# A change to a kernel

A Trainium2 kernel in raw Bass. Each change is traced through the code before it is run; then its result is given, and at the end why.

## The inputs

From the reference program:

~~~python
kernel_name = 'mk_xattn_ffn_d1_seqx_r4_2b3bef'
~~~

The reference program's inputs, by name, type and shape:

~~~text
x: float32 [8, 512, 512]
ctx_2048: float32 [8, 1601, 512]
L0_xattn_wq: float32 [512, 512]
L0_xattn_bq: float32 [512]
L0_xattn_wkv: float32 [1024, 512]
L0_xattn_bkv: float32 [1024]
L0_xattn_wp: float32 [512, 512]
L0_xattn_bp: float32 [512]
L0_ffn_w_gate: float32 [512, 8]
L0_ffn_wi_0: float32 [8, 512, 256]
L0_ffn_wi_1: float32 [8, 512, 256]
L0_ffn_wo: float32 [8, 256, 512]
~~~

## The kernel

This version passes the check below. Parts that the changes do not touch are left out, as marked.

~~~python
import itertools
from contextlib import ExitStack, contextmanager
import concourse.bass as bass
from concourse import mybir
F32 = mybir.dt.float32
F16 = mybir.dt.float16
BF16 = mybir.dt.bfloat16
I32 = mybir.dt.int32
U32 = mybir.dt.uint32
ALU = mybir.AluOpType
ACT = mybir.ActivationFunctionType
AX = mybir.AxisListType
P = 128
B, N, C = 8, 512, 512
M = 1601
H, DH = 16, 32
E, TOPK, FF = 8, 2, 256
CC = C // P
QT = N // P
HB = P // DH
NBLK = H // HB
# ... lines 22 to 32 left out
        def sem(name):
            sems.append(held.enter_context(nc.semaphore(name)))
            return sems[-1]
# ... lines 36 to 42 left out
        self.eng, self.sem, self.n = eng, sem, 0
# ... lines 44 to 80 left out
TERMS = 3
GROUP = 2
GROUPS = -(-KT // GROUP)
SLOTS = HB * GROUPS
UNITS = B * NBLK
LAST = UNITS * SLOTS
LAG = 3
NP = 4
KEY_CUTS = [0, 512, 896, 1280, M]
RANGE_TILES = [range(KEY_CUTS[r] // P, -(-KEY_CUTS[r + 1] // P)) for r in range(4)]
STACK_CUTS = [0, KEY_CUTS[3], M]
LATE_GROUP = KEY_CUTS[3] // (GROUP * P)
JOB_ORDER = [("k", 0), ("k", 1), ("v", 0), ("k", 2), ("v", 1), ("k", 3), ("v", 2), ("v", 3)]
FIRST_ORDER = [("k", 0), ("k", 1), ("k", 2), ("v", 0), ("v", 1), ("k", 3), ("v", 2), ("v", 3)]
FIRST_JOBS = [28, 31, 34, 37, 39, 43, 45, 47]
FIRST_QUERIES = [29, 36, 38, 40]
FIRST_CONTEXT = [10, 16, 26, 40]
NRAW = 4
BANKS = 3
SUM_LOW, SUM_HIGH = 0.5, float(2 ** 20)
OUT_HIGH = 1e30
TT = B * N // P
TILES = (B * N * TOPK + E * (P - 1)) // P
assert B * N * TOPK % P == 0
def group_tiles(g):
    return range(GROUP * g, min(GROUP * g + GROUP, KT))
def rows_of(kt):
    return P if kt < KT - 1 else TAIL
def steps_of(job):
    kind, _, r = job
    width = KEY_CUTS[r + 1] - KEY_CUTS[r] if kind == "k" else P
    return [width] * (TERMS * CC * (1 if kind == "k" else len(RANGE_TILES[r])))
OUT_SLOTS = dict(load=-6, bias=-2, round=0, ints=3, turn=6, stats=22)
OUT_SLOTS_END = dict(load=0, bias=4, round=0, ints=1, turn=2, stats=8)
NORM_SLOTS = dict(centre=0, high=1, low=2, xn_turn=7, xn_store=6)
NORM_SLOTS_END = dict(centre=0, high=1, low=2, xn_turn=3, xn_store=3)
QUANT_SLOTS = dict(q_round=0, q_ints=3, q_turn=6)
QUANT_SLOTS_FIRST = dict(q_round=0, q_ints=1, q_turn=2)
FOLLOWS = {
    "gate": dict(logits=1), "project": dict(y=1, x2=2, x2_store=8), "turn": dict(turned=1, project=4),
    "xn_turn": dict(xn_copy=1, gate=4), "q_turn": dict(q_turned=1), "q_project": dict(q_u=1, q_high=4, q_low=5, q_store=8),
    "wp_turn": dict(wp_copy=1), "wp_row": dict(wp_spread=1),
}
FOLLOWS_END = {
    "gate": dict(logits=1), "project": dict(y=1, x2=2, x2_store=3), "turn": dict(turned=1, project=2),
    "xn_turn": dict(xn_copy=1, gate=2), "q_turn": dict(q_turned=1), "q_project": dict(q_u=1, q_high=2, q_low=3, q_store=5),
    "wp_turn": dict(wp_copy=1), "wp_row": dict(wp_spread=1),
}
FIRST, END = -64, LAST + 48
class Plan:
    def __init__(self):
        self.table = {}
        for b in range(B):
            main = b > 0
            at = NBLK * (b - 1) * SLOTS if main else FIRST
# ... lines 136 to 149 stand in the diff
                self.put("q_project", b, kb, at + (82 + 6 * kb if main else FIRST_QUERIES[kb]))
            at = NBLK * (b + 1) * SLOTS
            main = b + 1 < B
            self.put("scales", b, 0, at + (26 if main else 10))
            self.put("aggregate", b, 0, at + (88 if main else 29))
            self.put("norm", b, 0, at + (88 if main else 29))
            for m in range(QT):
                self.put("amax", b, m, at + (18 + 2 * m if main else 6 + m))
                for name, d in (OUT_SLOTS if main else OUT_SLOTS_END).items():
                    self.put(name, b, m, at + d + (28 + 12 * m if main else 11 + 3 * m))
                for name, d in (NORM_SLOTS if main else NORM_SLOTS_END).items():
# ... lines 161 to 167 stand in the diff
        self.end = {}
        for u in range(UNITS):
            new = [(kind, u, r) for kind, r in (JOB_ORDER if u else FIRST_ORDER)]
            if u == 0:
                for job in new:
                    at = FIRST + FIRST_JOBS[new.index(job)]
                    slices.setdefault(at, []).extend((job, m) for m in range(len(steps_of(job))))
                    self.end[job] = at
                continue
            at = (u - 1) * SLOTS
            load = [len(group_tiles(s % GROUPS)) for s in range(SLOTS)]
            total = sum(sum(steps_of(job)) for job in new)
            slot_end = [sum(load[:s + 1]) * total / sum(load) for s in range(SLOTS)]
            spent = 0
            for job in new:
                for m, step in enumerate(steps_of(job)):
                    spent += step
                    s = at + min(sum(e < spent - 0.5 for e in slot_end), SLOTS - 1)
                    slices.setdefault(s, []).append((job, m))
                self.end[job] = s
        for job, s in self.end.items():
            self.put(job[0] + "_ends", job[1], job[2], s + 1)
            if job[0] == "k" and job[2] >= 2:
                self.put("stack", job[1], job[2] - 2, s + 3)
        for v in range(UNITS):
            self.put("normalise", v, 0, (v + 1) * SLOTS + (16 if v % NBLK == 2 else 5))
            self.put("queries", v, 0, (v - 1) * SLOTS + 16 if v else FIRST + 35)
        for name, x in (("small", 5), ("wq_scale", 11), ("wq_ints", 19), ("wq_turn", 20), ("wq_copy", 27), ("sx_turn", 21),
                        ("sx_copy", 26), ("kv_high_k", 17), ("kv_low_k", 25), ("kv_high_v", 30), ("kv_low_v", 33),
                        ("wp_scale", 48), ("wp_ints", 50), ("wp_row", 50)):
            self.put(name, 0, 0, FIRST + x)
        for half in range(2):
            self.put("wp_turn", 0, half, FIRST + 52 + half)
        self.work, self.bank, self.turn, self.finish = {}, {}, {}, {}
        free_from, count = [FIRST] * BANKS, [0] * BANKS
        waiting, alone_until = [], FIRST
        def start(job, until):
            n = min(range(BANKS), key=lambda n: free_from[n])
            self.bank[job], self.turn[job] = n, count[n]
            count[n] += 1
            free_from[n] = until
        for s in range(FIRST, END):
            inside = 0 <= s < LAST
            for job, m in slices.get(s, []):
                if m == 0:
                    assert min(free_from) <= s, (job, s)
                    start(job, self.end[job] + (3 if inside else 2))
                self.work.setdefault(s, []).append((job, m))
                if m == len(steps_of(job)) - 1:
                    self.finish[job] = len(self.finish) + 1
            for kind in FOLLOWS:
                waiting += [(kind, b, m) for b, m in self.at(kind, s)]
            while waiting and min(free_from) <= s and (not inside or alone_until <= s):
                job = waiting.pop(0)
                start(job, s + (4 if inside else 2))
                alone_until = s + 4
                self.finish[job] = len(self.finish) + 1
                self.work.setdefault(s, []).append((job, None))
                for name, d in (FOLLOWS if inside else FOLLOWS_END)[job[0]].items():
                    self.put(name, job[1], job[2], s + d)
        assert not waiting
    def put(self, name, b, m, s):
        assert FIRST <= s < END, (name, b, m, s)
        self.table.setdefault((name, s), []).append((b, m))
    def at(self, name, s):
        return self.table.get((name, s), [])
def attention_pass(nc, k, t):
    plan = Plan()
    with phase(nc) as (block, sem):
        scores, shifted, lows, used = (sem("a_" + x) for x in ("scores", "exp", "lows", "used"))
        projected, highs = sem("a_projected"), sem("a_highs")
        free = [sem(f"a_free{n}") for n in range(BANKS)]
        keys_in = [[sem(f"a_keys_in{h}{n}") for n in range(2)] for h in range(2)]
        queries_in = [sem(f"a_queries_in{n}") for n in range(2)]
        ctx_in = [sem(f"a_ctx_in{n}") for n in range(NRAW)]
        ctx_high, ctx_split = sem("a_ctx_high"), sem("a_ctx_split")
        out_copied, inverted, out_step, out_ready, dve_step = (
            sem("a_" + x) for x in ("out_copied", "inverted", "out_step", "out_ready", "dve_step"))
        x_in = [sem(f"a_x_in{n}") for n in range(2)]
        measured, q_measured, padded = sem("a_measured"), sem("a_q_measured"), sem("a_padded")
        rounded, o_ints, biased, x2_ready, rooted, centred, xn_high, xn_low = (
            sem("a_" + x) for x in ("rounded", "o_ints", "biased", "x2_ready", "rooted", "centred", "xn_high", "xn_low"))
        x2_out = [sem(f"a_x2_out{m}") for m in range(QT)]
        xn_out = [sem(f"a_xn_out{n}") for n in range(2)]
        q_in, q_rooted, q_centred, q_scaled, q_rounded, q_ints, q_high, q_low, sx_out, sx_in = (
            sem("a_" + x) for x in ("q_in", "q_rooted", "q_centred", "q_scaled", "q_rounded", "q_ints", "q_high",
                                    "q_low", "sx_out", "sx_in"))
        q_out = [sem(f"a_q_out{n}") for n in range(2)]
        scaled = sem("a_scaled")
        first_split = sem("a_first_split")
        first_in, first_keys = [sem(f"a_first_in{n}") for n in range(CC)], sem("a_first_keys")
        biases_in, rows_in, biases, gate_high, kv_in, kv_high, kv_low = (
            sem("a_" + x) for x in ("biases_in", "rows_in", "biases", "gate_high", "kv_in", "kv_high", "kv_low"))
# ... lines 261 to 266 stand in the diff
        w_q = [[t["p_low"][2 * n + half][:, :].bitcast(BF16).rearrange("p (t c) -> p t c", t=2) for half in range(2)]
               for n in range(2)]
        wq_ps = t["ps_s"][0][:, :].bitcast(BF16).rearrange("p (c o) -> p c o", c=CC)
        def high_of(kind, u, r):
            return 8 * u + (JOB_ORDER if u else FIRST_ORDER).index((kind, r)) + 1
        def wait_matmuls(eng, job):
            eng.wait_ge(projected, plan.finish[job])
        def wait_freed(eng, job):
            eng.wait_ge(free[plan.bank[job]], plan.turn[job] + 1)
        def freed(job):
            return free[plan.bank[job]]
        def bank(job):
            return t["ps_p"][plan.bank[job]]
        def token_rows(a, b, m):
            return a[(b * QT + m) * P:(b * QT + m + 1) * P, :]
        def wait_split(eng, count):
            if count <= CC:
                eng.wait_ge(first_split, count)
            else:
                eng.wait_ge(ctx_split, count - CC)
        def load_context(eng, b, n, landed):
            p = b * 4 * CC + n
            r, c = n // CC, n % CC
            a, e = KEY_CUTS[r], KEY_CUTS[r + 1]
            if p >= NRAW:
                wait_split(eng, p - NRAW + 1)
            eng.dma_start(t["ctx_raw"][p % NRAW][:, 0:e - a],
                          t["ctx_t"][b, c * P:(c + 1) * P, a:e]).then_inc(landed[p % NRAW], 16)
        def stack_keys(eng, u, h, heads, landed):
            wait_freed(eng, ("k", u, 2 + h))
            a, e = STACK_CUTS[h], STACK_CUTS[h + 1]
            for j in heads:
                for s in range(TERMS):
                    eng.dma_start(t["k_stack"][u % 2][s * DH:(s + 1) * DH, j, a:e],
                                  t["k_parts"][j * DH:(j + 1) * DH, s % 2, a:e]).then_inc(landed, 16)
        def wait_keys(eng, u, h):
            by_pool = TERMS * HB // 2 if u % 2 == 0 and h == 0 else 0
            eng.wait_ge(keys_in[h][u % 2], 16 * (TERMS * HB * (u // 2 + 1) - by_pool))
            if u == 0 and h == 0:
                eng.wait_ge(first_keys, 16 * by_pool)
        def context_low(eng, b, n):
            r, c = n // CC, n % CC
            a, e = KEY_CUTS[r], KEY_CUTS[r + 1]
            p = b * 4 * CC + n
            eng.wait_ge(ctx_high, p + 1)
            eng.tensor_tensor(t["ctx"][:, 1, c, a:e], t["ctx_raw"][p % NRAW][:, 0:e - a], t["ctx"][:, 0, c, a:e],
                              ALU.subtract).then_inc(ctx_split if p >= CC else first_split, 1)
        @block.sync
        def _(sp):
            def load_queries(v):
                sp.wait_ge(q_out[v % 2], 32 * (v // 2 + 1))
                if v >= 2:
                    sp.wait_ge(scores, SLOTS * (v - 1))
                b, kb = v // NBLK, v % NBLK
                for s in range(TERMS):
                    sp.dma_start(t["q_stack"][v % 2][s * DH:(s + 1) * DH, :, :],
                                 t["q_t"][1 if s == 2 else 0, kb, :, b * N:(b + 1) * N]
                                 .rearrange("(j d) n -> d j n", d=DH)).then_inc(queries_in[v % 2], 16)
            for s in range(FIRST, END):
                for b, _ in plan.at("q_load", s):
                    if b >= 1:
                        for n in range(2):
                            sp.wait_ge(q_out[n], 32 * (NBLK // 2) * b)
                    sp.dma_start(t["xm"][:, :, :],
                                 t["x"][b * N:(b + 1) * N, :].rearrange("(t p) c -> p t c", p=P)).then_inc(q_in, 16)
                    if b == 0:
                        sp.dma_start(wq_raw[:, :, :], t["wq"].rearrange("(t p) c -> p t c", p=P)).then_inc(wq_in, 16)
# ... lines 334 to 347 stand in the diff
                    sp.wait_ge(q_scaled, 2 * b + 1)
                    with nc.allow_non_contiguous_dma(reason="one scale for each token"):
                        sp.dma_start(t["sx"][b * N:(b + 1) * N].rearrange("(t p) -> p t", p=P),
                                     t["q_scale"][:, :]).then_inc(sx_out, 16)
                for b, _ in plan.at("sx_load", s):
                    sp.wait_ge(sx_out, 16 * b)
                    wait_freed(sp, ("q_project", b - 1, NBLK - 1))
                    sp.dma_start(t["sx_row"][:, :],
                                 t["sx"][b * N:(b + 1) * N][None, :].to_broadcast([P, N])).then_inc(sx_in, 16)
                for b, kb in plan.at("q_store", s):
                    i = b * NBLK + kb
                    sp.wait_ge(q_low, i + 1)
                    sp.dma_start(t["q_t"][:, kb, :, b * N:(b + 1) * N].rearrange("s p n -> p s n"),
                                 t["q_parts"][i % 2][:, :, :]).then_inc(q_out[i % 2], 16)
                    sp.dma_start(t["q_full"][kb, :, b * N:(b + 1) * N], t["xm"][:, kb, :]).then_inc(q_out[i % 2], 16)
                for b, m in plan.at("load", s):
                    i = b * QT + m
                    if i >= 2:
                        sp.wait_ge(x2_ready, i - 1)
                    else:
                        wait_freed(sp, ("wp_row", 0, 0))
                    sp.dma_start(t["x_in"][i % 2][:, :], token_rows(t["x"], b, m)).then_inc(x_in[i % 2], 16)
                for b, m in plan.at("x2_store", s):
                    sp.wait_ge(x2_ready, b * QT + m + 1)
                    sp.dma_start(token_rows(t["x2"], b, m), t["o_full"][b % 2][:, m, :]).then_inc(x2_out[m], 16)
                for b, m in plan.at("xn_store", s):
                    i = b * QT + m
                    sp.wait_ge(xn_low, i + 1)
                    sp.dma_start(token_rows(t["xn"], b, m),
                                 t["xn_parts"][i % 2][:, :, :].rearrange("p s c -> p (s c)").bitcast(F32)).then_inc(xn_out[i % 2], 16)
            for n in range(2):
                sp.wait_ge(xn_out[n], 16 * B * QT // 2)
        @block.tensor
        def _(pe):
            def do_scores(s):
                v, j, g = s // SLOTS, s % SLOTS // GROUPS, s % GROUPS
                if s >= 2:
                    pe.wait_ge(shifted, s - 1)
                if s % SLOTS == 0:
                    wait_keys(pe, v, 0)
                    pe.wait_ge(queries_in[v % 2], 16 * TERMS * (v // 2 + 1))
                if s % SLOTS == LATE_GROUP:
                    wait_keys(pe, v, 1)
                for n, kt in enumerate(group_tiles(g)):
                    r = rows_of(kt)
                    mm = pe.matmul(t["ps_s"][s % 2][0:r, n * N:(n + 1) * N],
                                   t["k_stack"][v % 2][0:TERMS * DH, j, kt * P:kt * P + r],
                                   t["q_stack"][v % 2][0:TERMS * DH, j, :], start=True, stop=True)
                mm.then_inc(scores, 1)
            def begin(job):
                if plan.turn[job] >= 1:
                    pe.wait_ge(freed(job), plan.turn[job])
            def project_keys(job, m):
                _, u, r = job
                c, term = m // TERMS, m % TERMS
                w_part, x_part = (0, 0, 1)[term], (0, 1, 0)[term]
                c0, a, e = u % NBLK * P, KEY_CUTS[r], KEY_CUTS[r + 1]
                if m == 0:
# ... lines 406 to 408 left out
                    wait_split(pe, CC * (4 * (u // NBLK) + r + 1))
# ... lines 410 to 413 left out
            def project_values(job, m):
# ... lines 415 to 417 left out
                c0 = C + u % NBLK * P
# ... lines 419 to 446 left out
            def turn_normed(job):
# ... lines 448 to 452 left out
                for part in range(2):
                    for c in range(CC):
                        at = (part * CC + c) * P
                        mm = pe.transpose(ps[:, at:at + P], t["xn_parts"][i % 2][:, part, c * P:(c + 1) * P],
                                          k["id16"][:, :])
                mm.then_inc(projected, 1)
            def project_gate(job):
# ... lines 460 to 462 left out
                for part in range(2):
                    for c in range(CC):
                        mm = pe.matmul(bank(job)[:, 0:2 * E], t["xn_t"][(b * QT + m) % 2][:, part, c, :], t["gate"][:, c, :],
                                       start=(part == 0 and c == 0), stop=(part == 1 and c == CC - 1))
# ... lines 467 to 485 left out
            def do_values(s):
                v, j, g = s // SLOTS, s % SLOTS // GROUPS, s % GROUPS
# ... lines 488 to 492 left out
                for n, kt in enumerate(group_tiles(g)):
# ... lines 494 to 497 left out
                    for low, part in enumerate((p_high, t["p_low"][s % NP])):
                        for q in range(QT):
                            mm = pe.matmul(t["ps_o"][:, q * VC:(q + 1) * VC],
                                           part[0:r, n * N + q * P:n * N + (q + 1) * P], val,
# ... lines 502 to 522 left out
            for s in range(FIRST, END):
# ... lines 524 to 555 left out
                    elif job[0] == "wp_row":
                        spread_wp(job)
                    else:
                        project_queries(job)
                if LAG <= s < LAST + LAG:
                    do_values(s - LAG)
        @block.scalar
        def _(act):
            def exponentials(s):
                g = s % GROUPS
                tiles = group_tiles(g)
                r = rows_of(tiles[-1])
                act.wait_ge(scores, s + 1)
                if s == 0:
                    act.wait_ge(kv_low, 2 * CC)
                if s >= NP:
                    act.wait_ge(used, s - NP + 1)
                act.activation(t["p"][s % NP][0:r, 0:len(tiles) * N], t["ps_s"][s % 2][0:r, 0:len(tiles) * N],
                               ACT.Exp, scale=float(DH) ** -0.5 / WSCALE).then_inc(shifted, 1)
            def keys_high(u, r):
                a, e = KEY_CUTS[r], KEY_CUTS[r + 1]
                wait_matmuls(act, ("k", u, r))
                if u == 0 and r == 0:
                    act.wait_ge(biases, 1)
                if u >= 1 and r == 0:
                    wait_keys(act, u - 1, 0)
                if u >= 1 and r == 3:
                    wait_keys(act, u - 1, 1)
                act.activation(t["k_parts"][:, 0, a:e], bank(("k", u, r))[:, 0:e - a], ACT.Identity,
                               bias=t["bk"][:, u % NBLK:u % NBLK + 1]).then_inc(highs, 1)
            def values_high(u, r):
                tiles = RANGE_TILES[r]
                wait_matmuls(act, ("v", u, r))
                if u >= 2 and r == 0:
                    act.wait_ge(used, SLOTS * (u - 1))
                act.copy(t["v"][u % 2][:, tiles[0]:tiles[-1] + 1, :, :].rearrange("p t h c -> p (t h) c")[:, :, 0:DH],
                         bank(("v", u, r))[:, 0:len(tiles) * P].rearrange("p (t d) -> p t d", d=DH)).then_inc(highs, 1)
            def copy_out(head):
                v, j = head // HB, head % HB
                act.wait_ge(used, GROUPS * (head + 1))
                if j == 0 and v >= 2:
                    act.wait_ge(out_ready, v - 1)
                act.copy(t["o_sums"][v % 2][:, j, :, :],
                         t["ps_o"][:, 0:QT * VC].rearrange("p (q c) -> p q c", q=QT)).then_inc(out_copied, 1)
            def context_high(b, n):
                p = b * 4 * CC + n
                r, c = n // CC, n % CC
                a, e = KEY_CUTS[r], KEY_CUTS[r + 1]
                if p < CC:
                    act.wait_ge(first_in[p], 16)
                else:
                    act.wait_ge(ctx_in[p % NRAW], 16 * (p // NRAW))
                if b >= 1 and c == 0:
                    wait_matmuls(act, ("v", NBLK * b - 1, r))
# ... lines 610 to 616 stand in the diff
                act.wait_ge(rounded, 1)
                for half in range(2):
                    act.activation(w_q[n][half][:, :, :], raw[:, 2 * half:2 * half + 2, :], ACT.Identity,
                                   bias=t["unround"][:, 0:1]).then_inc(ints, 1)
            with nc.allow_non_contiguous_dma(reason="one bias for each partition"):
                act.dma_start(t["bk"][:, :], t["bkv"][0:C].rearrange("(k p) -> p k", p=P)).then_inc(biases_in, 16)
                act.dma_start(t["bq"][:, :], t["bq_in"].rearrange("(k p) -> p k", p=P)).then_inc(biases_in, 16)
            act.dma_start(t["gate_raw"][:, :, :], t["w_gate"].rearrange("(c p) e -> p c e", p=P)).then_inc(rows_in, 16)
            act.dma_start(t["bv_row"][:, :], t["bkv"][C:2 * C][None, :].to_broadcast([P, C])).then_inc(rows_in, 16)
            act.dma_start(t["bp_row"][:, :], t["bp"][None, :].to_broadcast([P, C])).then_inc(rows_in, 16)
            for s in range(FIRST, END):
                for _ in plan.at("kv_high_k", s):
                    split_high(0)
                for _ in plan.at("kv_high_v", s):
                    split_high(1)
                for _ in plan.at("wq_ints", s):
                    weight_ints(0, wq_raw, wq_rounded, wq_ints)
                for _ in plan.at("wp_ints", s):
                    weight_ints(1, wp_raw, wp_rounded, wp_ints)
                if s > LAG and (s - LAG) % GROUPS == 0 and s <= LAST + LAG:
                    copy_out((s - LAG) // GROUPS - 1)
                if 0 <= s < LAST:
                    exponentials(s)
                for u, r in plan.at("k_ends", s):
                    keys_high(u, r)
                for u, r in plan.at("v_ends", s):
                    values_high(u, r)
                for b, n in plan.at("context", s):
                    context_high(b, n)
                for b, m in plan.at("q_centre", s):
                    act.wait_ge(q_rooted, b + 1)
                    act.activation(t["xm"][:, m, :], t["xm"][:, m, :], ACT.Identity,
                                   bias=t["q_nmean"][:, m:m + 1]).then_inc(q_centred, 1)
                for b, m in plan.at("q_round", s):
                    act.wait_ge(q_scaled, 2 * b + 2)
                    act.activation(t["xm"][:, m, :], t["xm"][:, m, :], ACT.Identity, bias=t["toround"][:, 0:1],
                                   scale=t["q_mul"][:, m:m + 1]).then_inc(q_rounded, 1)
                for b, m in plan.at("q_ints", s):
                    i = b * QT + m
                    act.wait_ge(q_rounded, i + 1)
                    if i >= 1:
                        wait_matmuls(act, ("q_turn", (i - 1) // QT, (i - 1) % QT))
                    act.activation(t["xq"][:, :], t["xm"][:, m, :], ACT.Identity,
                                   bias=t["unround"][:, 0:1]).then_inc(q_ints, 1)
                for b, m in plan.at("q_turned", s):
                    job = ("q_turn", b, m)
                    wait_matmuls(act, job)
                    if b >= 1 and m == 0:
                        wait_matmuls(act, ("q_project", b - 1, NBLK - 1))
                    act.copy(t["xq_t"][:, :, m * P:(m + 1) * P],
                             bank(job)[:, :].bitcast(BF16)[:, 0:C].rearrange("p (c n) -> p c n", c=CC)).then_inc(freed(job), 1)
                for b, kb in plan.at("q_high", s):
                    i = b * NBLK + kb
                    wait_freed(act, ("q_project", b, kb))
# ... lines 671 to 715 left out
        def _(dve):
# ... lines 717 to 725 left out
            def keys_low(u, r):
# ... lines 727 to 729 left out
                dve.scalar_tensor_tensor(out=t["k_parts"][:, 1, a:e], in0=bank(job)[:, 0:e - a],
                                         scalar=t["bk"][:, u % NBLK:u % NBLK + 1], in1=t["k_parts"][:, 0, a:e],
# ... lines 732 to 769 left out
            def split_low(part):
                for c in range(CC):
                    a, e = part * C, (part + 1) * C
                    dve.wait_ge(kv_high, part * CC + c + 1)
# ... lines 774 to 777 left out
            for s in range(FIRST, END):
# ... lines 779 to 818 left out
                if s > LAG + 2 and (s - LAG - 2) % SLOTS == 0 and s <= LAST + LAG + 2:
                    invert((s - LAG - 2) // SLOTS - 1)
# ... lines 821 to 835 left out
                for b, m in plan.at("q_amax", s):
                    dve.wait_ge(q_centred, b * QT + m + 1)
                    done(dve.tensor_reduce(t["q_amax"][:, m:m + 1], t["xm"][:, m, :], AX.X, ALU.max,
                                           apply_absolute_value=True))
                for b, _ in plan.at("q_scales", s):
# ... lines 841 to 844 left out
                    done(dve.tensor_tensor(t["tmp"][:, :], t["q_amax"][:, :], t["q_rstd"][:, :], ALU.mult))
# ... lines 846 to 865 left out
                for b, kb in plan.at("q_low", s):
                    i = b * NBLK + kb
# ... lines 868 to 871 left out
                for b, m in plan.at("amax", s):
                    dve.wait_ge(out_ready, NBLK * (b + 1))
# ... lines 874 to 883 left out
                    wait_matmuls(dve, job)
                    dve.scalar_tensor_tensor(out=t["o_full"][b % 2][:, m, :], in0=bank(job)[:, :],
                                             scalar=t["so"][:, m:m + 1], in1=t["sp_row"][:, :], op0=ALU.mult,
                                             op1=ALU.mult).then_inc(freed(job), 1)
                for b, m in plan.at("stats", s):
                    dve.wait_ge(x2_ready, b * QT + m + 1)
                    done(dve.bn_stats(t["st"][:, QT + m, :], t["o_full"][b % 2][:, m, :]))
                for b, _ in plan.at("aggregate", s):
                    mv = t["moments"][:, b * QT:(b + 1) * QT, :]
                    for m in range(QT):
                        last = dve.bn_aggr(mv[:, m, :], t["st"][:, QT + m, :])
                    done(last)
                    if b >= 1:
                        dve.wait_ge(xn_high, b * QT)
                    guess_inverse(mv[:, :, 1], t["var"][:, :], t["rstd"][:, :]).then_inc(measured, 1)
                for b, m in plan.at("low", s):
                    i = b * QT + m
                    dve.wait_ge(rooted, b + 1)
                    dve.wait_ge(xn_high, i + 1)
                    dve.scalar_tensor_tensor(out=t["xn_parts"][i % 2][:, 1, :], in0=t["o_full"][b % 2][:, m, :],
                                             scalar=t["rstd"][:, m:m + 1], in1=t["xn_parts"][i % 2][:, 0, :],
                                             op0=ALU.mult, op1=ALU.subtract).then_inc(xn_low, 1)
                for b, m in plan.at("logits", s):
                    job = ("gate", b, m)
                    wait_matmuls(dve, job)
                    dve.tensor_reduce(t["logits"][:, b * QT + m, :],
                                      bank(job)[:, 0:2 * E].rearrange("p (two e) -> p e two", two=2), AX.X,
                                      ALU.add).then_inc(freed(job), 1)
        @block.gpsimd
        def _(pool):
            out_done = Steps(pool, out_step)
            def normalise(v):
                b, kb = v // NBLK, v % NBLK
                sums, out = t["o_sums"][v % 2], t["o_full"][b % 2][:, :, kb * P:(kb + 1) * P]
                heads = out.rearrange("p q (j d) -> p j q d", d=DH)
                pool.wait_ge(out_copied, HB * (v + 1))
                if kb == 0 and b >= 2:
                    pool.wait_ge(xn_low, QT * (b - 1))
                out_done(pool.tensor_tensor(heads, sums[:, :, :, 0:DH], sums[:, :, :, DH:2 * DH], ALU.add))
                pool.wait_ge(inverted, v + 1)
                out_done(pool.tensor_tensor(heads, heads, t["o_inv"][:, v, :, :, None].to_broadcast([P, HB, QT, DH]),
                                            ALU.mult))
                pool.tensor_tensor(out, out, t["bv_row"][:, None, kb * P:(kb + 1) * P].to_broadcast([P, QT, P]),
                                   ALU.add).then_inc(out_ready, 1)
            def inverse_std(v, rstd):
                r = t["rstd_tmp"][:, :]
                for n in range(3):
                    out_done(pool.tensor_tensor(r, rstd, rstd, ALU.mult))
                    out_done(pool.tensor_tensor(r, r, v, ALU.mult))
                    out_done(pool.tensor_scalar(r, r, -0.5, 1.5, ALU.mult, ALU.add))
                    last = pool.tensor_tensor(rstd, rstd, r, ALU.mult)
                    if n < 2:
                        out_done(last)
                return last
            for s in range(FIRST, END):
# ... lines 939 to 952 stand in the diff
                        pool.wait_ge(q_centred, b * QT)
                        pool.wait_ge(q_scaled, 2 * b)
                    out_done(pool.tensor_scalar(t["q_nmean"][:, :], t["q_mv"][:, :, 0], -1.0, None, ALU.mult))
                    inverse_std(t["q_var"][:, :], t["q_rstd"][:, :]).then_inc(q_rooted, 1)
                for b, _ in plan.at("norm", s):
                    mv = t["moments"][:, b * QT:(b + 1) * QT, :]
                    pool.wait_ge(measured, b + 1)
                    if b >= 1:
                        pool.wait_ge(xn_low, b * QT)
                    out_done(pool.tensor_scalar(t["nmean"][:, :], mv[:, :, 0], -1.0, None, ALU.mult))
                    inverse_std(t["var"][:, :], t["rstd"][:, :]).then_inc(rooted, 1)
                for v, _ in plan.at("normalise", s):
                    normalise(v)
                for b, m in plan.at("bias", s):
                    i = b * QT + m
                    pool.wait_ge(x_in[i % 2], 16 * (i // 2 + 1))
                    pool.tensor_tensor(t["x_in"][i % 2][:, :], t["x_in"][i % 2][:, :], t["bp_row"][:, :],
                                       ALU.add).then_inc(biased, 1)
                for b, m in plan.at("x2", s):
                    i = b * QT + m
                    wait_freed(pool, ("project", b, m))
                    pool.wait_ge(biased, i + 1)
                    pool.tensor_tensor(t["o_full"][b % 2][:, m, :], t["o_full"][b % 2][:, m, :], t["x_in"][i % 2][:, :],
                                       ALU.add).then_inc(x2_ready, 1)
def attention(nc, k, t):
    with ExitStack() as held:
        sb = lambda name, shape, dt=F32: sbuf(nc, held, "a_" + name, shape, dt)
        t = dict(t)
        t["ctx"] = sb("ctx", [P, 2, CC, KT * P], F16)
        t["ctx_raw"] = [sb(f"ctx_raw{n}", [P, 512]) for n in range(NRAW)]
        t["v"] = [sb(f"v{n}", [P, KT, HB, VC], F16) for n in range(2)]
        t["k_stack"] = [sb(f"k_stack{n}", [TERMS * DH, HB, M], F16) for n in range(2)]
        t["k_parts"] = sb("k_parts", [P, 2, M], F16)
        t["p"] = [sb(f"p{n}", [P, GROUP * N]) for n in range(NP)]
        t["p_low"] = [sb(f"p_low{n}", [P, GROUP * N], F16) for n in range(NP)]
        t["q_stack"] = [sb(f"q_stack{n}", [TERMS * DH, HB, N], F16) for n in range(2)]
        t["o_sums"] = [sb(f"o_sums{n}", [P, HB, QT, VC]) for n in range(2)]
        t["o_full"] = [sb(f"o_full{n}", [P, QT, C]) for n in range(2)]
        t["oq"], t["oq_t"] = sb("oq", [P, C], BF16), sb("oq_t", [P, CC, P], BF16)
        t["x_in"] = [sb(f"x_in{n}", [P, C]) for n in range(2)]
        t["xn_parts"] = [sb(f"xn_parts{n}", [P, 2, C], F16) for n in range(2)]
        t["xn_t"] = [sb(f"xn_t{n}", [P, 2, CC, P], F16) for n in range(2)]
        t["xm"], t["xq"], t["xq_t"] = sb("xm", [P, QT, C]), sb("xq", [P, C], BF16), sb("xq_t", [P, CC, N], BF16)
        t["q_parts"] = [sb(f"q_parts{n}", [P, 2, N], F16) for n in range(2)]
        t["sx_row"], t["unround"] = sb("sx_row", [P, N]), sb("unround", [P, 1])
        t["toround"] = sb("toround", [P, 1])
        t["gate_raw"] = sb("gate_raw", [P, CC, E])
        t["w_amax"], t["w_scale"], t["w_inv"] = (sb(n, [P, 2, CC]) for n in ("w_amax", "w_scale", "w_inv"))
        t["st"], t["q_mv"] = sb("st", [P, 2 * QT, 6]), sb("q_mv", [P, QT, 2])
        for name in ("q_nmean", "q_rstd", "q_amax", "q_scale", "q_mul", "tmp", "o_amax", "so", "o_mul", "nmean", "rstd",
                     "var", "q_var", "rstd_tmp"):
            t[name] = sb(name, [P, QT])
        t["ps_s"] = [held.enter_context(nc.psum_tensor(f"ps_s{n}", [P, GROUP * N], F32)) for n in range(2)]
        t["ps_o"] = banks(nc, held, ["ps_o"])[0]
        t["ps_p"] = banks(nc, held, [f"ps_p{n}" for n in range(BANKS)])
# ... lines 1008 to 1035 left out
def attention_with_maximum(nc, k, t):
    ROUNDS = [range(0, 8), range(8, KT)]
    with ExitStack() as held:
# ... lines 1039 to 1054 left out
        with nc.Fori(0, B) as b, nc.Fori(0, NBLK) as kb, phase(nc) as (block, sem):
# ... lines 1056 to 1063 left out
            def _(sp):
                sp.dma_start(ctx[:, :, :], t["ctx_t"][bass.ds(b, 1), :, :].rearrange("a (c p) n -> p (a c) n", p=P)).then_inc(loaded, 16)
                for n in range(2):
                    sp.dma_start(w[:, n, :, :], t["wkv_t"][:, bass.ds(kb * P + n * C, P)].rearrange("(c p) f -> p c f", p=P)).then_inc(loaded, 16)
# ... lines 1068 to 1165 left out
def project_outputs(nc, k, t):
    with ExitStack() as held:
# ... lines 1168 to 1182 left out
        with nc.Fori(0, B // ROUNDS) as i, phase(nc) as (block, sem):
# ... lines 1184 to 1311 left out
            def _(pe):
# ... lines 1313 to 1332 left out
                for n in range(ROUNDS):
# ... lines 1334 to 1351 left out
                    for m in range(QT):
                        for part in range(2):
                            for c in range(CC):
                                last = pe.matmul(ps_g[:, m * 2 * E:(m + 1) * 2 * E],
                                                 parts_t[:, part, c, m * P:(m + 1) * P], t["gate"][:, c, :],
                                                 start=(part == 0 and c == 0), stop=(part == 1 and c == CC - 1))
# ... lines 1358 to 1362 left out
def route(nc, k, t):
    with ExitStack() as held, phase(nc) as (block, sem):
# ... lines 1365 to 1367 left out
        def weight_piece(e, n, part):
            return t["wi"][:, e, part, 2 * n:2 * n + 2, :] if n < 2 else t["wo"][:, e, part, :, :]
# ... lines 1370 to 1405 left out
        before = sb("before", [P, P])
# ... lines 1407 to 1605 left out
def run_experts(nc, k, t):
    with ExitStack() as held, phase(nc) as (block, sem):
# ... lines 1608 to 1613 left out
        it = [sb(f"it{n}", [P, 2, MB, P], F16) for n in range(2)]
# ... lines 1615 to 1630 left out
        def _(pool):
# ... lines 1632 to 1647 left out
            def scatter(n):
                pool.wait_ge(added, n + 1)
                pool.indirect_dma_start(
                    out=t["out"][:, :], out_offset=bass.IndirectOffsetOnAxis(ap=t["targets"][:, n:n + 1], axis=0),
                    in_=z[n % NZ][:, :], in_offset=None,
                    bounds_check=B * N - 1, oob_is_err=False).then_inc(z_out[n % NZ], 16)
# ... lines 1654 to 1670 left out
        def _(pe):
# ... lines 1672 to 1691 left out
            def turn_inner(n):
# ... lines 1693 to 1695 left out
                for part in range(2):
                    for m in range(MB):
                        at = (part * MB + m) * P
                        last = pe.transpose(ps_i[n % 2][:, at:at + P], parts[n % 2][:, part, m * P:(m + 1) * P],
# ... lines 1700 to 1787 left out
def program(nc, x, ctx_t, wq, bq, wkv_t, bkv, wp, bp, w_gate, wi_0, wi_1, w_out, out):
    x = x.rearrange("b n c -> (b n) c")
    out = out.rearrange("b n c -> (b n) c")
    t = {"x": x, "out": out, "ctx_t": ctx_t, "wkv_t": wkv_t, "bkv": bkv, "bq_in": bq, "wi_0": wi_0, "wi_1": wi_1,
         "w_out": w_out, "wq": wq, "wp": wp, "bp": bp, "w_gate": w_gate}
    for name, shape, dt in (
        ("q_full", (NBLK, P, B * N), F32),
        ("q_t", (2, NBLK, P, B * N), F16),
        ("sx", (B * N,), F32),
        ("o", (B * N, C), F32),
        ("xr", (B * N, 2 * C), F32),
# ... lines 1799 to 1802 left out
    with ExitStack() as held:
# ... lines 1804 to 1810 left out
        with ExitStack() as outputs:
# ... lines 1812 to 1815 left out
            with ExitStack() as early:
                t["wkv"] = sbuf(nc, early, "wkv", [P, 2, CC, 2 * C], F16)
                t["wq_t"] = sbuf(nc, early, "wq_t", [P, CC, C], BF16)
                t["bk"], t["bv_row"] = sbuf(nc, early, "bk", [P, NBLK], F32), sbuf(nc, early, "bv_row", [P, C], F32)
                t["sq"], t["bq"] = (sbuf(nc, early, n, [P, NBLK], F32) for n in ("sq", "bq"))
# ... lines 1821 to 1832 left out
def kernel(**inputs):
# ... lines 1834 to 1847 left out
    args.append(nc.dram_tensor("out_0_dram", (B, N, C), F32, kind="ExternalOutput").ap())
# ... lines 1849 to 1851 left out
~~~

## The check

Each version is built for the chip and then run in the instruction-level simulator with its race detector on. The run must end, and the outputs must be finite and agree with the reference within bounds. A version can fail by a data race, a semaphore race, a deadlock, NaN or inf, wrong values, a read of memory that it has not written, or a refusal by the build. The simulator fills memory that was never written with NaN and refuses most reads of bytes that still belong to an earlier tile. The race detector takes semaphore waits and drains, with what follows from them, as order. Queue order serves between TensorE's matmuls and transposes, except in the row-tile case below; on another engine it does not order a compute instruction's write after an earlier compute instruction's read, whatever the distance. It also counts as data races, when nothing orders them, two engines on one PSUM bank and 32-partition quadrant, reads included; two matmuls from different row tiles of one tiling mode into one bank and quadrant; and two Pool instructions in which different Q7 cores both read or both write the same 16 partitions, the cores being counted from each operand's start partition. A wait on an engine's compute instruction covers its earlier compute instructions. Most reads of SBUF or PSUM bytes last written under another tensor's name are refused, padding included.

## Change 1, to the kernel above

~~~diff
--- before.py
+++ after.py
@@ -136,14 +136,14 @@
             self.put("q_load", b, 0, at)
             self.put("q_aggregate", b, 0, at + (14 if main else 9))
             self.put("q_norm", b, 0, at + (15 if main else 9))
-            self.put("q_scales", b, 0, at + (34 if main else 20))
+            self.put("q_scales", b, 0, at + (31 if main else 20))
             if main:
                 self.put("sx_store", b, 0, at + 36)
                 self.put("sx_load", b, 0, at + 58)
             for m in range(QT):
                 self.put("q_stats", b, m, at + (6 + 2 * m if main else 6))
-                self.put("q_centre", b, m, at + (24 + 2 * m if main else 13))
-                self.put("q_amax", b, m, at + (27 + 2 * m if main else 18))
+                self.put("q_centre", b, m, at + (21 + 2 * m if main else 13))
+                self.put("q_amax", b, m, at + (24 + 2 * m if main else 18))
                 for name, d in (QUANT_SLOTS if main else QUANT_SLOTS_FIRST).items():
                     self.put(name, b, m, at + d + (36 + 12 * m if main else 21 + m))
             for kb in range(NBLK):
@@ -161,7 +161,7 @@
                     self.put(name, b, m, at + d + (100 + 8 * m if main else 30 + 3 * m))
             for r in range(4):
                 for c in range(CC):
-                    at = (NBLK * b - 2) * SLOTS + (12, 19, 25, 31)[r] + (0, 2, 3, 5)[c] if b else FIRST + FIRST_CONTEXT[r]
+                    at = (NBLK * b - 2) * SLOTS + 13 + 7 * r + (0, 2, 3, 5)[c] if b else FIRST + FIRST_CONTEXT[r]
                     self.put("context", b, CC * r + c, at)
                     self.put("context_load", b, CC * r + c, at - 6 if b else FIRST + (0, 4, 12, 42)[r])
         slices = {}
@@ -261,6 +261,7 @@
         wq_in, wq_rounded, wq_ints, wq_turned, wq_copied, wp_in, wp_rounded, wp_ints, sx_cut, sx_turned, sx_made = (
             sem("a_" + x) for x in ("wq_in", "wq_rounded", "wq_ints", "wq_turned", "wq_copied", "wp_in", "wp_rounded",
                                     "wp_ints", "sx_cut", "sx_turned", "sx_made"))
+        kv_in_v = sem("a_kv_in_v")
         kv_raw = t["p"]
         wq_raw, wp_raw = t["o_full"]
         sx_diag, wp_diag = (t["x_in"][n][:, :].rearrange("p (t n) -> p t n", t=QT) for n in range(2))
@@ -334,14 +335,12 @@
                         for part in range(2):
                             for c in range(CC):
                                 sp.dma_start(kv_raw[c][:, part * C:(part + 1) * C],
-                                             t["wkv_t"][c * P:(c + 1) * P, part * C:(part + 1) * C]).then_inc(kv_in, 16)
+                                             t["wkv_t"][c * P:(c + 1) * P, part * C:(part + 1) * C]).then_inc((kv_in, kv_in_v)[part], 16)
                 for u, h in plan.at("stack", s):
                     stack_keys(sp, u, h, range(HB) if u or h else range(HB // 2), keys_in[h][u % 2])
                 for v, _ in plan.at("queries", s):
                     load_queries(v)
                 for b, n in plan.at("context_load", s):
-                    if b or n >= CC:
-                        load_context(sp, b, n, ctx_in)
                     if b == 0 and n == 2 * CC - 1:
                         sp.dma_start(wp_raw[:, :, :], t["wp"].rearrange("(t p) c -> p t c", p=P)).then_inc(wp_in, 16)
                 for b, _ in plan.at("sx_store", s):
@@ -610,7 +609,7 @@
                 act.copy(t["ctx"][:, 0, c, a:e], t["ctx_raw"][p % NRAW][:, 0:e - a]).then_inc(ctx_high, 1)
             def split_high(part):
                 for c in range(CC):
-                    act.wait_ge(kv_in, 16 * (part * CC + c + 1))
+                    act.wait_ge((kv_in, kv_in_v)[part], 16 * CC)
                     act.mul(t["wkv"][:, 0, c, part * C:(part + 1) * C], kv_raw[c][:, part * C:(part + 1) * C],
                             WSCALE).then_inc(kv_high, 1)
             def weight_ints(n, raw, rounded, ints):
@@ -939,14 +938,17 @@
                 if s == 0:
                     pool.wait_ge(rows_in, 48)
                 for b, n in plan.at("context_load", s):
-                    if b == 0 and n < CC:
-                        load_context(pool, b, n, first_in)
+                    if b == 0 and n < 2 * CC:
+                        load_context(pool, b, n, first_in if n < CC else ctx_in)
                 for u, h in plan.at("stack", s):
                     if u == 0 and h == 0:
                         stack_keys(pool, u, h, range(HB // 2, HB), first_keys)
                 for b, n in plan.at("context", s):
                     if b >= 1 or n >= CC:
                         context_low(pool, b, n)
+                        ahead = b * 4 * CC + n + NRAW
+                        if ahead < B * 4 * CC:
+                            load_context(pool, ahead // (4 * CC), ahead % (4 * CC), ctx_in)
                 for b, _ in plan.at("q_norm", s):
                     pool.wait_ge(q_measured, b + 1)
                     if b >= 1:
~~~

### Trace

1. Hunks in order.
   - Plan, main batches: `q_scales` 34→31, `q_centre` 24+2m→21+2m, `q_amax` 27+2m→24+2m. Touches `xm`, `q_nmean`, `q_rstd`, `q_amax`, `tmp`, `q_mul`, `q_scale`.
   - Plan: context offsets (12,19,25,31)→13+7r for b≥1.
   - New semaphore `kv_in_v`.
   - SP: the V half of the wkv loads increments `kv_in_v`. SP no longer calls `load_context`; the `wp_raw` load stays.
   - ACT: `split_high` waits for 16*CC on its half's semaphore.
   - Pool: it issues loads n=0..7 of batch 0, and after each of its `context_low` calls it loads chunk p+4 into `ctx_raw[p%4]`.

2. Constants: KT=13, GROUPS=7, SLOTS=28, LAST=896. For main batch b the query base is 112(b-1), and the context base is 112(b-1)+56.

3. Query chain. Pool's `q_norm` is at +15; ACT centres at 21, 23, 25, 27; DVE takes amax at 24, 26, 28, 30; scales follow at 31. Every producer slot is below its consumer's. Can ACT, blocked at 21 on `q_rooted`, starve Pool before 15? In that unit Pool runs `normalise` at +5, which waits `out_copied` (ACT slot 3) and `inverted` (DVE slot 5). `q_norm` itself waits only for counts b*QT and 2b, from the batch before. No cycle arises.

4. Do the earlier amax slots interleave badly with output work? Output `amax` of batch b-2 falls at 18..24 and `scales` at 26, on the same DVE. `q_amax` writes only its own [P,4] tensor, and each call goes through `done`. The order of `scales` (26) before `q_scales` (31) is as it was (26, 34), so `tmp` use is not reordered. The body of `scales` is left out.
   `q_mul` is rewritten at 31. Its readers, `q_round` of b-1, are earlier ACT instructions, and DVE has waited `q_centred` for this batch, which covers them. `sx_store` at 36 still follows 31.

5. Context slots against the previous unit's projections. One unit has 39180 columns over 52 load units, 753.46 each. Cumulative ends: k0 8.15, k1 14.27, v0 22.42, k2 28.54, v1 34.66, k3 39.77, v2 45.88, v3 52. Those are slots 4, 7, 11, 15, 18, 21, 24, 27. `context_high` at c==0 waits for v(4b-1,r), ending at 11, 18, 24, 27; the new slots are 13, 20, 27, 34. All are later.
   The key job of range r precedes the value job of range r on PE, so that wait covers both readers of `ctx`.

6. Is the new context late for PE? Unit 4b starts at base+28: k0 at 28, k1 at 32, k2 at 39, k3 at 46. Pool's lows end at 18, 25, 32, 39. Each range ends before its key job begins, and `wait_split(pe, CC*(4*(u//NBLK)+r+1))` guards it anyway. Slots rise with p (13,15,16,18,20,...,39), so ACT, Pool and the counts keep chunk order.

7. Pool's first trips. At FIRST, loads 0..3 go out with `first_in`. At FIRST+4, p=4..7 call `wait_split(pool, 1..4)`, that is `first_split`≥1..4. Pool stands there until the lows of chunks 0..3, at FIRST+10. Can those depend on Pool work after FIRST+4? ACT's `context_high` for p<CC waits `first_in`, already issued; ACT's first wait on Pool is `q_centre` at FIRST+13. The other engine's low pass (its call is in left-out lines) waits `ctx_high`, and `context_low` gives `first_split`. DVE's printed query work before +10 is stats and aggregate, which precede `q_norm`. The visible Pool loop does nothing between but `q_norm` at +9, whose `q_rooted` the printed ACT code waits for at +13. DVE's `small` at +5 is left out; the printed Pool code produces nothing earlier that it could wait for. The wait resolves.

8. Later trips. At FIRST+16, p=4: Pool waits `ctx_high`≥5, runs low (`ctx_split`=1), then loads 8 after `wait_split(9-4=5)`, that is `ctx_split`≥1, its own completion. The two readers of `ctx_raw[0]` are ACT's copy (covered by `ctx_high`) and Pool's subtract (covered by `ctx_split`). Before those, load 4 had landed, since ACT waited `ctx_in[0]`≥16. So the DMA write is ordered after all accesses.
   Middle: p=15 at FIRST+40 loads 19 = batch 1, n=3, of width 512, fitting [P,512]. Batch 1 consumes p=16 at slot 69, with ACT waiting `ctx_in[0]`≥16*4; increments came from p=4, 8, 12, 16, which is four.
   Last: p=123 loads 127; p=124..127 fail `ahead < 128`. Each chunk from 4 to 127 is loaded once: 4..7 from the plan, 8..127 ahead. No wait lacks its load.

9. Could two loads on one `ctx_in` be in flight together? Load p+4 is issued only after ACT has seen load p's full count, so partial increments cannot mix. All `ctx_in` increments now come from Pool's queue. The Trainium skill's DMA page says the full 16 is what proves landing, and each wait asks for that.

10. Batch 1's chunks now sit in `ctx_raw` from about FIRST+40 to slot 69. Printed aliases use `p`, `o_full`, `x_in`, `p_low` and `ps_s`, never `ctx_raw`. Nothing printed overwrites them.

11. Removed SP waits. Which SP transfer leaned on them? `stack_keys` waits for the freed bank, `load_queries` waits `q_out` and `scores`, and `load` waits `x2_ready` or the freed `wp_row` bank. `xn_store` waits `xn_low`. The `wp` load into `o_full[1]` has no earlier user in this phase, and SP reaches it unblocked. None needs the context chain.

12. wkv loads: four DMAs on each semaphore, and `split_high` waits 64, exactly the total. Part 0 reads columns 0:C, part 1 C:2C, so each wait covers its bytes. The old prefix counts let DMAs in flight fill each other's counts; the new form does not. `exponentials(0)` still waits `kv_low` 8 before `p` is reused. One more semaphore gives about 83 named here, below the 256 on the core, of which some are reserved.

13. Pool operand rules: the DMAs are fp32 to fp32, DRAM to SBUF, with contiguous rows, and no PSUM is touched. The k2 bank wait in Pool's `stack` at FIRST+37 needs range 2 lows from FIRST+26, earlier in Pool's order.

14. Weighing: no printed line yields a fault. The riskiest new access is Pool's DMA into `ctx_raw[p%4]` right after its own subtract, closed by `wait_split(eng, p - NRAW + 1)` together with `eng.wait_ge(ctx_high, p + 1)`. The remaining doubt lies in left-out DVE lines in the first slots. The forecast is that the version will pass.

Verdict before the run: it passes the check (chance of passing: 88 in 100).

### Result

The version passed the check.

## Why change 1 passed

A near version failed with a semaphore race:

~~~text
SemaphoreRace: Activation (I-26951) waits for semaphore $170 a_kv_in >= 16, which can be met by SP (I-91) (incremented it to 16) and also by SP (I-98) (incremented it to 128): on hardware the wait may pass after either.
~~~

From that version to this one:

~~~diff
--- before.py
+++ after.py
@@ -262,4 +262,5 @@
             sem("a_" + x) for x in ("wq_in", "wq_rounded", "wq_ints", "wq_turned", "wq_copied", "wp_in", "wp_rounded",
                                     "wp_ints", "sx_cut", "sx_turned", "sx_made"))
+        kv_in_v = sem("a_kv_in_v")
         kv_raw = t["p"]
         wq_raw, wp_raw = t["o_full"]
@@ -335,5 +336,5 @@
                             for c in range(CC):
                                 sp.dma_start(kv_raw[c][:, part * C:(part + 1) * C],
-                                             t["wkv_t"][c * P:(c + 1) * P, part * C:(part + 1) * C]).then_inc(kv_in, 16)
+                                             t["wkv_t"][c * P:(c + 1) * P, part * C:(part + 1) * C]).then_inc((kv_in, kv_in_v)[part], 16)
                 for u, h in plan.at("stack", s):
                     stack_keys(sp, u, h, range(HB) if u or h else range(HB // 2), keys_in[h][u % 2])
@@ -609,5 +610,5 @@
             def split_high(part):
                 for c in range(CC):
-                    act.wait_ge(kv_in, 16 * (part * CC + c + 1))
+                    act.wait_ge((kv_in, kv_in_v)[part], 16 * CC)
                     act.mul(t["wkv"][:, 0, c, part * C:(part + 1) * C], kv_raw[c][:, part * C:(part + 1) * C],
                             WSCALE).then_inc(kv_high, 1)
~~~

The easiest place to break was the wkv load. In the kernel before the change, SP issued context chunks 4 to 7 after the eight wkv DMAs. ACT waited for their `ctx_in` at FIRST+16, before `split_high(0)` at FIRST+17. That wait likely covered all eight `kv_in` increments. Change 1 moves those loads to Pool, so the cover is gone.

The near version kept `act.wait_ge(kv_in, 16 * (part * CC + c + 1))`. Its first wait, `>= 16`, could be met after I-91 (16) or I-98 (128), as the message says.

This version gives each half its own semaphore and waits with `act.wait_ge((kv_in, kv_in_v)[part], 16 * CC)`. That is 64, the total of the four DMAs on it, so no subset can meet the wait.

The deciding rule is the message's, and the Trainium skill's DMA page supports it: DMAs in flight on one semaphore can fill each other's counts. That page also says completion is not FIFO per issuing engine; the cover that the checker appears to have accepted in the old kernel is not run on a chip.

The trace in hindsight. The forecast was right. Step 12 decided it: four DMAs, a wait for 64, exactly the total. It named the fault of the old prefix counts, but not why this change made the split necessary. Step 11 looked only at what SP's own transfers needed and missed that ACT's `ctx_in` wait on SP had likely covered the wkv loads for the checker.

Step 3 is false: "`q_norm` itself waits only for counts b*QT and 2b". The code also has `pool.wait_ge(q_measured, b + 1)`, a count of this batch. By name its producer is the aggregate at +14, below 15, so the conclusion stands, though that body is left out.

Steps 4 and 7 rest partly on left-out DVE bodies. The pass settles, for the simulator, step 7's doubt about a cycle in the first slots and the doubt over `tmp`.

To carry over. When DMAs move from one issuing engine to another, list the waits on them that also covered earlier DMAs of the old queue. Each semaphore shared by several of those earlier DMAs then needs a wait for its full total rather than a prefix, unless another wait that the waiting engine has already passed still covers them, or the increments beyond the prefix are ordered after the wait or after the increments that it counts.
